# A change to a kernel

A Trainium2 kernel in raw Bass. Each change is traced through the code before it is run; then its result is given, and at the end why.

## The inputs

From the reference program:

~~~python
kernel_name = 'mk_gps_d1_gnn_r8_0906a6'
~~~

The reference program's inputs, by name, type and shape:

~~~text
x: float32 [12500, 256]
src: int32 [212500]
dst: int32 [212500]
L0_gnn_W1: float32 [256, 128]
L0_gnn_b1: float32 [128]
L0_gnn_W2: float32 [128, 256]
L0_gnn_b2: float32 [256]
L0_mix_W_qk: float32 [2, 256, 256]
L0_mix_b_qk: float32 [2, 256]
L0_mix_W_v: float32 [256, 256]
L0_mix_b_v: float32 [256]
L0_mix_gamma: float32 [256]
L0_mix_beta: float32 [256]
L0_ffn_attention_mask: float32 [8, 1, 1, 512]
L0_ffn_wr: float32 [256, 1]
L0_ffn_br: float32 [1]
L0_ffn_w1: float32 [256, 1024]
L0_ffn_b1: float32 [1024]
L0_ffn_w2: float32 [1024, 256]
L0_ffn_b2: float32 [256]
~~~

## The kernel

This version passes the check below. Parts that the changes do not touch are left out, as marked.

~~~python
import concourse.bass as bass
from concourse import mybir
from contextlib import ExitStack
import math
def gps_layer_kernel(nc, x, src, dst, W1, b1, W2, b2, W_qk, b_qk, W_v, b_v, gamma, beta, attention_mask, wr, br,
                     w1, fb1, w2, fb2, out):
    f32, bf16, i32, i16 = mybir.dt.float32, mybir.dt.bfloat16, mybir.dt.int32, mybir.dt.int16
    ALU, ACT, AX = mybir.AluOpType, mybir.ActivationFunctionType, mybir.AxisListType
    ds = bass.ds
    P = 128
    N, D = x.shape
    F = W1.shape[1]
    HID = w1.shape[1]
    E = src.shape[0]
    TILES = math.ceil(N / P)
    LAST = N - (TILES - 1) * P
    KD, KH = D // P, HID // P
    HALF = 8
    PAIR = 2 * HALF
    PAIRS = 4 * math.ceil(math.ceil(E / (PAIR * P)) / 4)
    SETS = 4
    ROW = PAIR * P
    CHUNKS = PAIRS * PAIR
    EDGES_IN_LAST = E - (PAIRS - 1) * ROW
    PAD_NODE = TILES * P - 1
    GROUP = 14
    GROUPS = TILES // GROUP
    KSEL = max(1, int(0.5 * N)) - 1
    EPS = 1e-5
# ... lines 30 to 32 left out
    with ctx:
        def sb(name, shape, dt=f32):
            return ctx.enter_context(nc.sbuf_tensor(name, shape, dt))
        def sem(name):
            return ctx.enter_context(nc.semaphore(name))
        table = [nc.dram_tensor(f"table{i}", [TILES * P, F], f32).ap() for i in range(2)]
        base_rows = nc.dram_tensor("base_rows", [TILES * P, D], f32).ap()
        xs = sb("xs", [P, TILES, D])
        acc = sb("acc", [P, TILES, F])
        src_idx = sb("src_idx", [P, CHUNKS + 2 * PAIR], i16)
        dst_of = sb("dst_of", [P, CHUNKS], i16)
        idx_now = sb("idx_now", [P, SETS, PAIR], i32)
        ident = sb("ident", [P, P])
        iota_n = sb("iota_n", [P, P])
# ... lines 47 to 50 left out
        wts = sb("wts", [P, TILES])
# ... lines 52 to 58 left out
        fb2row = sb("fb2row", [P, D])
        fb1col = sb("fb1col", [P, KH])
        brcol = sb("brcol", [P, 1])
        epscol = sb("epscol", [P, 1])
        drel = sb("drel", [P, HALF])
        sm = sb("sm", [P, 64])
        ARENA = 12000
        arena = sb("arena", [P, ARENA])
        at = [0]
        def carve(*dims, dt=f32, start=None):
            if start is not None:
                at[0] = start
            n = math.prod(dims)
            words = n if dt != bf16 else n // 2
            v = arena[:, at[0]:at[0] + words]
            at[0] += words
            assert at[0] <= ARENA, at[0]
            if dt != f32:
                v = v.bitcast(dt)
            names = " ".join("abcd"[:len(dims)])
            sizes = {"abcd"[i]: dims[i] for i in range(len(dims))}
            return v if len(dims) == 1 else v.rearrange(f"p ({names}) -> p {names}", **sizes)
        oh_r = carve(2, PAIR, P, dt=bf16, start=0)
        oh_q = carve(2, PAIR, TILES, dt=bf16)
        r_of = carve(CHUNKS)
        q_of = carve(CHUNKS)
        xnA = carve(2, D)
        xTA = carve(2, D)
        ring = carve(2 * PAIR, F, start=0)
        S = carve(HALF, P)
# ... lines 89 to 95 left out
        ET = carve(KD, P)
        En = carve(KD, P)
        Gs = carve(KD, D)
        GT = carve(KD, D)
# ... lines 100 to 110 left out
        H = carve(KH, P)
        prod = H[:, 0:2, :]
        ones_m = carve(P, start=0)
        lower = carve(P)
        cmp_ = carve(TILES)
        gt = carve(TILES)
        eq = carve(TILES)
        colsum = carve(TILES)
        before = carve(TILES)
        selw = carve(TILES)
        zer = carve(TILES)
        accf = acc[:, :, :].rearrange("p t f -> p (t f)")
# ... lines 123 to 126 left out
        HG = GROUP // 2
        STEPS = TILES // HG
        SLOTS = TILES * F // (HG * D)
        tail = accf.rearrange("p (s j d) -> p s j d", s=SLOTS, j=HG)
        rng = sm[:, 0:4]
        rng_i = sb("rng_i", [P, 4], i32)
        rrow = accf[0:1, 4 * ROW:4 * ROW + 20 * PAIRS].rearrange("p (r n) -> p r n", r=10)
        stats = sb("stats", [P, 6])
        stats2 = sb("stats2", [P, 2, 6])
        mv = sb("mv", [P, 2])
        statsA = sb("statsA", [P, GROUP, 6])
# ... lines 138 to 140 left out
        bank = [ctx.enter_context(nc.psum_tensor(f"bank{i}", [P, 512], f32)) for i in range(8)]
# ... lines 142 to 145 left out
        pDeg = bank[7]
# ... lines 147 to 152 left out
        s_const = sem("constants_made")
# ... lines 154 to 165 left out
        s_hAe = sem("h1_evacuated")
        s_oh = sem("one_hots_ready")
        s_ohu = sem("one_hots_used")
        s_sq = sem("sqrt_degrees_ready")
        s_scaled = sem("table1_tiles_ready")
        s_tab1 = sem("table1_written")
        s_ctl = sem("control_table_ready")
# ... lines 173 to 219 left out
        s_base = sem("base_rows_ready")
        s_basew = sem("base_rows_written")
        s_wd = sem("weighted_rows_ready")
        s_cnt = sem("selection_counts")
        s_sel = sem("selection_chain")
        s_tl = [sem(f"base_back{i}") for i in range(SLOTS)]
        s_to = [sem(f"sums_out{i}") for i in range(SLOTS)]
# ... lines 227 to 232 left out
        SMALL_LOADS = 14
        def row(ap, n=P):
            return ap.rearrange("(a n) -> a n", a=1).broadcast_to([n, ap.shape[0]])
        def bc(ap, shape):
            return ap.broadcast_to(shape)
        def read_control(eng, engine_type, g):
            _, words = nc.values_load_multi_w_load_instructions(
                ctl[0:1, ds(g, 1), 0:3].rearrange("p a c -> p (a c)"), engines=[engine_type], min_val=0,
                max_val=(1 << 31) - 1)
            words = [eng.snap(w) for w in words]
            def within(value, least, most):
                return eng.snap(nc.s_assert_within(
                    value, least, most, skip_runtime_bounds_check_because="the kernel's own control table holds no other"))
            batches = []
            for w in words[0:2]:
                lo = within((w >> 16) & 0xFF, 0, TILES - 1)
                hi = within(w >> 24, 1, TILES)
                batches.append((lo, hi, eng.snap(w & 0xFFFF)))
            rel = words[2]
            t0 = within(rel & 0x7F, 0, TILES - 1)
            f0 = eng.snap((rel >> 7) & 1)
            t1 = within((rel >> 8) & 0x7F, 0, TILES - 1)
            f1 = eng.snap((rel >> 15) & 1)
            return batches, (t0, f0), (t1, f1)
# ... lines 257 to 287 left out
            def load_base(i):
                if i >= SLOTS:
                    sp.wait_ge(s_to[i % SLOTS], 16)
                sp.dma_start(tail[:, i % SLOTS, :, :], base_t[:, i * HG:(i + 1) * HG, :]).then_inc(s_tl[i % SLOTS], 16)
# ... lines 292 to 342 left out
        def _(act):
# ... lines 344 to 356 left out
            for e in range(2):
                for b in range(PAIR // 4):
# ... lines 359 to 361 left out
                    to = (dst_of if e == 0 else src_idx)[:, 0:CHUNKS].rearrange("p (g c) -> p g c", c=PAIR)
                    act.activation(to[:, :, 4 * b:4 * b + 4], view, ACT.Copy).then_inc(s_eTe, 1)
            def tile_a(g, j, first):
                n = g * GROUP + j
                if not (first and j < 2):
                    act.wait_ge(s_TA, n - 1)
                act.activation(xnA[:, j % 2, :], xs[:, ds(n, 1), :].rearrange("p a d -> p (a d)"), ACT.Identity,
                               bias=nmr[:, ds(n, 1)], scale=rstd[:, ds(n, 1)]).then_inc(s_xnA, 1)
            def tile_b(g, j, first):
                n = g * GROUP + j
                act.wait_ge(s_TA, n + 1)
                if not (first and j < 2):
                    act.wait_ge(s_hA, n - 1)
                act.activation(xTA[:, j % 2, :], bank[2 + j % 2][:, 0:D], ACT.Copy).then_inc(s_TAe, 1)
            def tile_c(g, j):
                n = g * GROUP + j
                act.wait_ge(s_hA, n + 1)
                act.activation(acc[:, ds(n, 1), :].rearrange("p a d -> p (a d)"), bank[4 + j % 2][:, 0:F],
                               ACT.Copy).then_inc(s_hAe, 1)
            def group(g, first):
                act.wait_ge(s_mvA, g + 1)
                act.activation(rstd[:, ds(g * GROUP, GROUP)], ssq[:, :], ACT.Sqrt, bias=epscol[:, 0:1],
                               scale=1.0 / D).then_inc(s_sdA, 1)
                act.wait_ge(s_rstd, g + 1)
                for j in range(GROUP + 2):
                    if j < GROUP:
                        tile_a(g, j, first)
                    if 1 <= j <= GROUP:
                        tile_b(g, j - 1, first)
                    if j >= 2:
                        tile_c(g, j - 2)
            group(0, True)
            with act.Fori(1, GROUPS) as g:
                group(g, False)
            act.wait_ge(s_ohu, PAIRS)
            act.activation(dinv[:, :], pDeg[:, 0:TILES], ACT.Sqrt, bias=1.0).then_inc(s_sq, 1)
            act.wait_ge(s_scaled, 1)
            act.dma_start(Wk, W_qk[1].rearrange("(k p) e -> p k e", p=P)).then_inc(s_mz, 16)
# ... lines 400 to 402 left out
            def mix(t, n):
                act.wait_ge(s_mG, t + 1)
                act.activation(xn, xs[:, ds(t, 1), :].rearrange("p a d -> p (a d)"), ACT.Identity,
                               bias=nmr[:, ds(t, 1)], scale=rstd[:, ds(t, 1)]).then_inc(s_mxn, 1)
                act.wait_ge(s_mT, t + 1)
                act.activation(xT.rearrange("p k n -> p (k n)"), pT[:, 0:D], ACT.Copy).then_inc(s_mTe, 1)
# ... lines 409 to 427 left out
            with act.Fori(0, TILES) as t:
                act.activation(xnD, xs[:, ds(t, 1), :].rearrange("p a d -> p (a d)"), ACT.Identity,
                               bias=nmr[:, ds(t, 1)], scale=rstd[:, ds(t, 1)]).then_inc(s_dxn, 1)
                act.wait_ge(s_dT, t + 1)
                act.activation(T3.rearrange("p k n -> p (k n)"), pT[:, 0:3 * P], ACT.Copy).then_inc(s_dTe, 1)
# ... lines 433 to 442 left out
        def _(pe):
            pe.wait_ge(s_const, 3)
            for e in range(2):
                pe.wait_ge(s_rowsf, e + 1)
# ... lines 447 to 458 left out
                last = nc.tensor.transpose(bank[6][0:1, i * P:i * P + PAIRS], rng[0:PAIRS, i:i + 1],
                                           ident[0:PAIRS, 0:PAIRS])
            last.then_inc(s_rngT, 1)
            pe.wait_ge(s_small, 16 * 12)
            def transposes_a(g, j, first):
                n = g * GROUP + j
                pe.wait_ge(s_xnA, n + 1)
                if not (first and j < 2):
                    pe.wait_ge(s_TAe, n - 1)
                for k in range(KD):
                    last = nc.tensor.transpose(bank[2 + j % 2][:, k * P:(k + 1) * P],
                                               xnA[:, j % 2, k * P:(k + 1) * P], ident[:, :])
                last.then_inc(s_TA, 1)
            def h1_a(g, j, first):
                n = g * GROUP + j
                pe.wait_ge(s_TAe, n + 1)
                if not (first and j < 2):
                    pe.wait_ge(s_hAe, n - 1)
                for k in range(KD):
                    last = nc.tensor.matmul(bank[4 + j % 2][:, 0:F], xTA[:, j % 2, k * P:(k + 1) * P], gW1[:, k, :],
                                            start=(k == 0), stop=(k == KD - 1))
                last.then_inc(s_hA, 1)
            def group(g, first):
                for j in range(GROUP + 1):
                    if j < GROUP:
                        transposes_a(g, j, first)
                    if j >= 1:
                        h1_a(g, j - 1, first)
# ... lines 487 to 489 left out
            def degrees(gg, first, last_gg):
                for par in range(2):
                    pe.wait_ge(s_oh, gg * 2 + par + 1)
                    for c in range(PAIR):
                        last = nc.tensor.matmul(pDeg[:, 0:TILES], oh_r[:, par, c, :], oh_q[:, par, c, :],
                                                start=(first and par == 0 and c == 0),
                                                stop=(last_gg and par == 1 and c == PAIR - 1))
                    last.then_inc(s_ohu, 1)
                return last
            degrees(0, True, False)
            with pe.Fori(1, PAIRS // 2 - 1) as gg:
                degrees(gg, False, False)
            degrees(PAIRS // 2 - 1, False, True)
            pe.wait_ge(s_ctl, 1)
            def visit(layer, batch, gg, quarter, t):
                v = batch[2] + t
                h = quarter % 2
                pe.wait_ge(s_gath[layer][quarter], gg * (16 * HALF) + 16 * HALF)
                pe.wait_ge(s_fl[layer], v + 1)
                for k in range(HALF):
                    q = k // 4
                    if k % 4 == 0:
                        pe.wait_ge(s_S[layer][q], v + 1)
                    last = nc.tensor.matmul(visit_sum[h][:, 0:F], S[:, k, :], ring[:, quarter * HALF + k, :],
                                            start=(k == 0), stop=(k == HALF - 1))
                    if k == 3:
                        last.then_inc(s_Su[layer][0], 1)
                last.then_inc(s_sum[layer], 1)
            def other_visits(layer, batch, gg, quarter):
                lo, hi, _ = batch
                with pe.If(hi > lo + 1):
                    with pe.Fori(lo + 1, hi) as t:
                        visit(layer, batch, gg, quarter, t)
            def mix_1(t):
                pe.wait_ge(s_mxn, t + 1)
                for k in range(KD):
                    last = nc.tensor.transpose(pT[:, k * P:(k + 1) * P], xn[:, k * P:(k + 1) * P], ident[:, :])
                last.then_inc(s_mT, 1)
            def mix_keys(t):
                pe.wait_ge(s_mTe, t + 1)
                for e in range(KD):
                    for k in range(KD):
                        last = nc.tensor.matmul(pK[:, e * P:(e + 1) * P], Wk[:, k, e * P:(e + 1) * P], xT[:, k, :],
                                                start=(k == 0), stop=(k == KD - 1))
                last.then_inc(s_mK, 1)
            def mix_2(t):
                pe.wait_ge(s_mE, t + 1)
                for k in range(KD):
                    last = nc.tensor.transpose(pE[:, k * P:(k + 1) * P], ET[:, k, :], ident[:, :])
                last.then_inc(s_mET, 1)
            def mix_3(t):
                pe.wait_ge(s_mEe, t + 1)
                for k in range(KD):
                    last = nc.tensor.matmul(pG[:, k * D:(k + 1) * D], En[:, k, :], xn, start=True, stop=True)
                last.then_inc(s_mG, 1)
# ... lines 545 to 595 left out
            def ff_1(t):
                pe.wait_ge(s_dxn, t + 1)
                pe.wait_ge(s_aggs, t + 1)
                nc.tensor.transpose(pT[:, 0:P], aggs, ident[:, :])
                for k in range(KD):
                    last = nc.tensor.transpose(pT[:, (k + 1) * P:(k + 2) * P], xnD[:, k * P:(k + 1) * P], ident[:, :])
                last.then_inc(s_dT, 1)
            def ff_mixed(t):
                pe.wait_ge(s_dTe, t + 1)
                nc.tensor.matmul(pY1[:, 0:D], T3[:, 0, :], gW2[:, :], start=True, stop=False)
                for k in range(KD):
                    last = nc.tensor.matmul(pY1[:, 0:D], T3[:, k + 1, :], Pmix[:, k, :], start=False,
                                            stop=(k == KD - 1))
                last.then_inc(s_y1, 1)
            def ff_2(t):
                pe.wait_ge(s_ln, t + 1)
                for k in range(KD):
                    last = nc.tensor.transpose(pT[:, k * P:(k + 1) * P], ln[:, k * P:(k + 1) * P], ident[:, :])
                last.then_inc(s_lT, 1)
            def ff_hidden(t):
                pe.wait_ge(s_lTe, t + 1)
                for h in range(KH):
                    for k in range(KD):
                        last = nc.tensor.matmul(pH[h // 4][:, (h % 4) * P:(h % 4 + 1) * P],
                                                fw1[:, k, h * P:(h + 1) * P], T3[:, k, :],
                                                start=(k == 0), stop=(k == KD - 1))
                last.then_inc(s_h, 1)
            def ff_3(t):
                pe.wait_ge(s_H, t + 1)
                for h in range(KH):
                    last = nc.tensor.matmul(pY[:, 0:D], H[:, h, :], fw2[:, h, :], start=(h == 0), stop=(h == KH - 1))
                last.then_inc(s_y, 1)
            with pe.Fori(0, PAIRS // 2) as gg:
                for par in range(2):
                    g = gg * 2 + par
                    (b0, b1), (t0, f0), (t1, f1) = read_control(pe, mybir.EngineType.PE, g)
                    with pe.If(f1 > 0):
                        ff_3(t1)
                    with pe.If(f0 > 0):
                        ff_1(t0)
                    visit(1, b0, gg, 2 * par, b0[0])
                    with pe.If(f0 > 0):
                        ff_mixed(t0)
                    other_visits(1, b0, gg, 2 * par)
                    visit(1, b1, gg, 2 * par + 1, b1[0])
                    with pe.If(f0 > 0):
                        ff_2(t0)
# ... lines 643 to 651 left out
                ff_2(t)
                ff_hidden(t)
                ff_3(t)
            pe.wait_ge(s_sel, 2)
            for i in range(32):
                pe.wait_ge(s_sel, 4 + 4 * i)
                nc.tensor.matmul(bank[2][:, 0:1], ones_m, sm[:, 50:51], start=True, stop=True).then_inc(s_cnt, 1)
            pe.wait_ge(s_sel, 2 + 4 * 32 + 3)
            nc.tensor.matmul(bank[2][:, 0:TILES], ones_m, eq, start=True, stop=True)
            nc.tensor.matmul(bank[3][:, 0:TILES], lower, eq, start=True, stop=True)
            nc.tensor.matmul(bank[4][:, 0:1], ones_m, sm[:, 51:52], start=True, stop=True).then_inc(s_cnt, 1)
        @block.vector
        def _(dve):
            steps = [0]
            def link(ins):
                steps[0] += 1
                ins.then_inc(s_dve, 1)
                dve.wait_ge(s_dve, steps[0])
            dve.memset(epscol[:, :], EPS)
# ... lines 671 to 689 left out
                link(dve.tensor_copy(hi_r.rearrange("p (g h) -> p g h", h=2)[:, :, h],
                                     bank[6][0:1, (2 + h) * P:(2 + h) * P + PAIRS]))
            dve.memset(zero_r, 0.0)
            dve.memset(one_r, 1.0)
            link(dve.scalar_tensor_tensor(cnt_r, hi_r, 1.0, lo_r, ALU.add, ALU.subtract))
            link(dve.tensor_tensor_scan(vin_r, cnt_r, zero_r, 0.0, ALU.add, ALU.add))
            lo2 = lo_r.rearrange("p (g h) -> p g h", h=2)
            link(dve.tensor_tensor(m_r, lo2[:, :, 0], lo2[:, :, 1], ALU.min))
            link(dve.tensor_tensor_scan(done_r[:, ::-1], m_r[:, ::-1], m_r[:, ::-1], 1e9, ALU.min, ALU.min))
            link(dve.memset(rel_r, 0.0))
# ... lines 700 to 707 left out
            link(dve.tensor_scalar(hi_i, hi_r.rearrange("p (g h) -> p g h", h=2), 1.0, None, ALU.add))
            link(dve.tensor_scalar(hi_i, hi_i, 24, None, ALU.logical_shift_left))
            link(dve.tensor_tensor(wi, wi, hi_i, ALU.bitwise_or))
            tmp_r = rrow[:, 0, 0:PAIRS + 2]
            done_w = rrow[:, 1, 0:PAIRS + 1]
            link(dve.scalar_tensor_tensor(tmp_r, flag_r, 128.0, rel_r, ALU.mult, ALU.add))
            link(dve.scalar_tensor_tensor(done_w, tmp_r[:, 0:PAIRS + 1], 256.0, tmp_r[:, 1:PAIRS + 2], ALU.mult,
# ... lines 715 to 717 left out
            def stats_of_group(g):
# ... lines 719 to 726 left out
                dve.tensor_tensor(ssq[:, :], se, so, ALU.add)
                dve.tensor_tensor(dif[:, :], me, mo, ALU.subtract).then_inc(s_bn, 1)
                dve.wait_ge(s_bn, g * 3 + 2)
                dve.scalar_tensor_tensor(dif[:, :], dif[:, :], float(D) / 4, dif[:, :], ALU.mult, ALU.mult)\
# ... lines 731 to 737 left out
                dve.scalar_tensor_tensor(nmr[:, gs], mean2[:, :], -0.5, rstd[:, gs],
                                         ALU.mult, ALU.mult).then_inc(s_rstd, 1)
            with dve.Fori(0, GROUPS) as g:
                stats_of_group(g)
# ... lines 742 to 746 left out
            link(dve.tensor_copy(q_of, q_i))
            link(dve.tensor_copy(r_of, r_i))
            dve.wait_ge(s_const, 4)
            def one_hots(gg, first):
                for par in range(2):
                    if not first:
                        dve.wait_ge(s_ohu, gg * 2 + par - 1)
                    cols = ds(gg * (2 * PAIR) + par * PAIR, PAIR)
                    for to, of, width in ((oh_r, r_of, P), (oh_q, q_of, TILES)):
                        last = dve.tensor_tensor(
                            to[:, par, :, :], bc(iota_n[:, 0:width].rearrange("p (a n) -> p a n", a=1), [P, PAIR, width]),
                            bc(of[:, cols].rearrange("p (c a) -> p c a", a=1), [P, PAIR, width]), ALU.is_equal)
                    last.then_inc(s_oh, 1)
            one_hots(0, True)
            with dve.Fori(1, PAIRS // 2) as gg:
                one_hots(gg, False)
            dve.wait_ge(s_sq, 1)
            link(dve.reciprocal(dinv[:, :], dinv[:, :]))
            dve.wait_ge(s_hAe, TILES)
            for g in range(GROUPS):
                gs = slice(g * GROUP, (g + 1) * GROUP)
                dve.tensor_tensor(acc[:, gs, :], acc[:, gs, :],
                                  bc(dinv[:, gs].rearrange("p (t a) -> p t a", a=1), [P, GROUP, F]),
                                  ALU.mult).then_inc(s_scaled, 1)
            dve.wait_ge(s_eTe, 8)
            dve.tensor_copy(idx_now[:, 0:2, :], src_idx[:, 0:2 * PAIR].rearrange("p (a c) -> p a c", a=2))\
# ... lines 773 to 785 left out
            GROUPS_DONE = GROUPS
            def build(layer, batch, g, h, t):
                v = batch[2] + t
                done = GROUPS_DONE if layer == 0 else 0
                dve.tensor_scalar(drel[:, :], dst_of[:, ds(g * PAIR + h * HALF, HALF)], tile_base[:, ds(t, 1)], None,
                                  ALU.subtract).then_inc(s_drel[layer], 1)
                dve.wait_ge(s_drel[layer], v + (done + 1))
                for q in range(2):
                    if q == 0:
                        dve.wait_ge(s_Su[layer][0], v + 1)
                    else:
                        dve.wait_ge(s_fl[layer], v + 1)
                    dve.tensor_tensor(S[:, 4 * q:4 * q + 4, :],
                                      bc(iota_n[:, :].rearrange("p (a n) -> p a n", a=1), [P, 4, P]),
                                      bc(drel[:, 4 * q:4 * q + 4].rearrange("p (c a) -> p c a", a=1), [P, 4, P]),
                                      ALU.is_equal).then_inc(s_S[layer][q], 1)
            def add(layer, batch, h, t):
                v = batch[2] + t
                dve.wait_ge(s_sum[layer], v + 1)
                a = acc[:, ds(t, 1), :].rearrange("p a f -> p (a f)")
                dve.tensor_tensor(a, visit_sum[h][:, 0:F], a, ALU.add).then_inc(s_fl[layer], 1)
            def other_visits(layer, batch, g, h):
                lo, hi, _ = batch
                with dve.If(hi > lo + 1):
                    with dve.Fori(lo + 1, hi) as t:
                        build(layer, batch, g, h, t)
                        add(layer, batch, h, t)
                dve.sem_inc(s_free[layer], 1)
            def next_indices(layer, g):
                dve.tensor_copy(idx_now[:, ds((g + 2) % SETS, 1), :].rearrange("p a c -> p (a c)"),
                                src_idx[:, ds(g * PAIR + 2 * PAIR, PAIR)]).then_inc(s_idx[layer], 1)
            def finish_layer_1(t):
                a = acc[:, ds(t, 1), :].rearrange("p a f -> p (a f)")
                di = dinv[:, ds(t, 1)]
                dve.scalar_tensor_tensor(a, a, di, b1row[:, :], ALU.mult, ALU.add).then_inc(s_fin0, 1)
                dve.wait_ge(s_fin0, t + 1)
                dve.tensor_scalar(a, a, 0.0, di, ALU.max, ALU.mult).then_inc(s_fin, 1)
            def mix_1(t, n):
                k = [0]
                def step(ins):
                    k[0] += 1
                    ins.then_inc(s_mch, 1)
                    dve.wait_ge(s_mch, t * 5 + k[0])
# ... lines 829 to 837 left out
            def mix_3(t):
                dve.wait_ge(s_mE, t + 1)
                dve.tensor_tensor(sm[:, 18:20], sm[:, 18:20], sm[:, 22:24], ALU.mult).then_inc(s_mch2, 1)
                dve.wait_ge(s_mch2, t + 1)
                dve.tensor_tensor(sm[:, 18:20], sm[:, 18:20], sm[:, 26:28], ALU.add)
                dve.wait_ge(s_mG, t + 2)
                for k in range(KD):
                    last = dve.scalar_tensor_tensor(Gs[:, k, :], Gs[:, k, :], sm[:, 22 + k:23 + k],
                                                    pG[:, k * D:(k + 1) * D], ALU.mult, ALU.add)
                last.then_inc(s_mu, 1)
# ... lines 848 to 902 left out
            class Chain:
                PER = 7
                def __init__(self):
                    self.k = 0
                def step(self, t, ins):
                    self.k += 1
                    assert self.k <= Chain.PER
                    ins.then_inc(s_dch, 1)
                    dve.wait_ge(s_dch, t * Chain.PER + self.k)
            def ff_1(t, ch):
                ch.step(t, dve.tensor_scalar(aggs, acc[:, ds(t, 1), :].rearrange("p a f -> p (a f)"), dinv[:, ds(t, 1)],
                                             None, ALU.mult))
                dve.sem_inc(s_aggs, 1)
                ch.step(t, dve.tensor_tensor(x1, xs[:, ds(t, 1), :].rearrange("p a f -> p (a f)"), crow[:, :],
                                             ALU.add))
                dve.sem_inc(s_passed, 1)
            def ff_norm(t, ch):
                dve.wait_ge(s_y1, t + 1)
                ch.step(t, dve.tensor_tensor(x1, x1, pY1[:, 0:D], ALU.add))
                ch.step(t, dve.bn_stats(stats[:, :], x1))
                dve.sem_inc(s_passed, 1)
                dve.bn_aggr(mv[:, :], stats[:, :]).then_inc(s_var, 1)
                dve.wait_ge(s_sd, t + 1)
                ch.step(t, dve.reciprocal(sm[:, 41:42], sm[:, 40:41]))
                dve.tensor_scalar(ln, x1, mv[:, 0:1], sm[:, 41:42], ALU.subtract, ALU.mult).then_inc(s_ln, 1)
            def ff_route(t, ch):
                dve.wait_ge(s_ln, t + 1)
                dve.wait_ge(s_basew, t * 16 + 16)
                dve.tensor_tensor(base, x1, ln, ALU.add).then_inc(s_base, 1)
                dve.wait_ge(s_base, t + 1)
                ch.step(t, dve.tensor_tensor_reduce(out=x1, in0=ln, in1=wrrow[:, :], scale=1.0, scalar=0.0,
                                                    op0=ALU.mult, op1=ALU.add, accum_out=sm[:, 42:43]))
                ch.step(t, dve.tensor_tensor(sm[:, 43:44], sm[:, 42:43], brcol[:, :], ALU.add))
                dve.tensor_copy(wts[:, ds(t, 1)], sm[:, 43:44])
                assert ch.k == Chain.PER
            def ff_3(t):
                rows = xs[:, ds(t, 1), :].rearrange("p a f -> p (a f)")
                dve.wait_ge(s_y, t + 1)
                dve.tensor_tensor(rows, pY[:, 0:D], fb2row[:, :], ALU.add).then_inc(s_yb, 1)
                dve.wait_ge(s_yb, t + 1)
                dve.tensor_scalar(rows, rows, sm[:, 43:44], None, ALU.mult).then_inc(s_wd, 1)
            with dve.Fori(0, PAIRS) as g:
                (b0, b1), (t0, f0), (t1, f1) = read_control(dve, mybir.EngineType.DVE, g)
                ch = Chain()
                next_indices(1, g)
                build(1, b0, g, 0, b0[0])
                with dve.If(f0 > 0):
                    ff_1(t0, ch)
                with dve.If(f1 > 0):
                    ff_3(t1)
                add(1, b0, 0, b0[0])
                other_visits(1, b0, g, 0)
                build(1, b1, g, 1, b1[0])
                with dve.If(f0 > 0):
                    ff_norm(t0, ch)
                add(1, b1, 1, b1[0])
                other_visits(1, b1, g, 1)
# ... lines 960 to 967 left out
                ff_norm(t, ch)
                ff_route(t, ch)
                ff_3(t)
            n_sel = [0]
            def sel(ins):
                n_sel[0] += 1
                ins.then_inc(s_sel, 1)
                dve.wait_ge(s_sel, n_sel[0])
            key, cand, bits, msk = (sb_i for sb_i in (
                sm[:, 52:53].bitcast(i32), sm[:, 53:54].bitcast(i32), sm[:, 54:55].bitcast(i32),
                sm[:, 55:56].bitcast(i32)))
            dve.wait_ge(s_wd, TILES)
            dve.memset(ones_m, 1.0)
            dve.memset(zer, 0.0)
# ... lines 982 to 984 left out
            link(dve.tensor_tensor(lower, lower, ident[:, :], ALU.subtract))
            link(dve.tensor_scalar(sm[:, 57:58], lower[:, LAST:LAST + 1], 1.0, 3.0e38, ALU.subtract, ALU.mult))
            link(dve.tensor_tensor(wts[:, TILES - 1:TILES], wts[:, TILES - 1:TILES], lower[:, LAST:LAST + 1], ALU.mult))
            sel(dve.tensor_tensor(wts[:, TILES - 1:TILES], wts[:, TILES - 1:TILES], sm[:, 57:58], ALU.add))
            sel(dve.memset(key, 0))
            for i in range(32):
                b = 31 - i
                bit = (1 << b) if b < 31 else -(1 << 31)
                link(dve.tensor_scalar(cand, key, bit, None, ALU.bitwise_or))
                link(dve.tensor_scalar(msk, cand, 31, None, ALU.arith_shift_right))
                link(dve.tensor_scalar(msk, msk, 0x7FFFFFFF, -1, ALU.bitwise_and, ALU.bitwise_xor))
                sel(dve.tensor_tensor(bits, cand, msk, ALU.bitwise_xor))
                sel(dve.tensor_scalar(cmp_, wts[:, :], bits.bitcast(f32), 0.0, ALU.is_ge, ALU.add,
                                      accum_out=sm[:, 50:51]))
                dve.wait_ge(s_cnt, i + 1)
                sel(dve.tensor_scalar(sm[:, 58:59], bank[2][:, 0:1], float(KSEL), None, ALU.is_ge))
                link(dve.tensor_scalar(msk, sm[:, 58:59], -1.0, None, ALU.mult))
                link(dve.tensor_scalar(msk, msk, bit, None, ALU.bitwise_and))
                sel(dve.tensor_tensor(key, key, msk, ALU.bitwise_or))
            link(dve.tensor_scalar(msk, key, 31, None, ALU.arith_shift_right))
            link(dve.tensor_scalar(msk, msk, 0x7FFFFFFF, -1, ALU.bitwise_and, ALU.bitwise_xor))
            link(dve.tensor_tensor(bits, key, msk, ALU.bitwise_xor))
            thr = bits.bitcast(f32)
            sel(dve.tensor_scalar(gt, wts[:, :], thr, 0.0, ALU.is_gt, ALU.add, accum_out=sm[:, 51:52]))
            sel(dve.tensor_scalar(eq, wts[:, :], thr, None, ALU.is_equal))
            sel(dve.memset(colsum, 0.0))
            dve.wait_ge(s_cnt, 33)
            link(dve.tensor_copy(colsum, bank[2][:, 0:TILES]))
            link(dve.tensor_tensor_scan(before, colsum, zer, 0.0, ALU.add, ALU.add))
            link(dve.tensor_tensor(before, before, colsum, ALU.subtract))
# ... lines 1015 to 1025 left out
_INS = ['x', 'src', 'dst', 'L0_gnn_W1', 'L0_gnn_b1', 'L0_gnn_W2', 'L0_gnn_b2', 'L0_mix_W_qk', 'L0_mix_b_qk',
        'L0_mix_W_v', 'L0_mix_b_v', 'L0_mix_gamma', 'L0_mix_beta', 'L0_ffn_attention_mask', 'L0_ffn_wr', 'L0_ffn_br',
        'L0_ffn_w1', 'L0_ffn_b1', 'L0_ffn_w2', 'L0_ffn_b2']
_OUTS = [((12500, 256), 'float32')]
def kernel(**inputs):
# ... lines 1031 to 1036 left out
    for name in _INS:
        a = _np.ascontiguousarray(inputs[name])
        arrays[f"in_{name}_dram"] = a
        args.append(nc.dram_tensor(f"in_{name}_dram", a.shape, _mybir.dt.from_np(a.dtype), kind="ExternalInput").ap())
    for i, (shape, dtype) in enumerate(_OUTS):
        dt = _mybir.dt.from_np(_np.dtype(dtype))
        args.append(nc.dram_tensor(f"out_{i}_dram", shape, dt, kind="ExternalOutput").ap())
# ... lines 1044 to 1048 left out
~~~

## The check

Each version is built for the chip and then run in the instruction-level simulator with its race detector on. The run must end, and the outputs must be finite and agree with the reference within bounds. A version can fail by a data race, a semaphore race, a deadlock, NaN or inf, wrong values, a read of memory that it has not written, or a refusal by the build. The simulator fills memory that was never written with NaN and refuses most reads of bytes that still belong to an earlier tile.

## Change 1, to the kernel above

~~~diff
--- before.py
+++ after.py
@@ -18,6 +18,7 @@
     HALF = 8
     PAIR = 2 * HALF
     PAIRS = 4 * math.ceil(math.ceil(E / (PAIR * P)) / 4)
+    WIN = 4
     SETS = 4
     ROW = PAIR * P
     CHUNKS = PAIRS * PAIR
@@ -37,6 +38,8 @@
             return ctx.enter_context(nc.semaphore(name))
         table = [nc.dram_tensor(f"table{i}", [TILES * P, F], f32).ap() for i in range(2)]
         base_rows = nc.dram_tensor("base_rows", [TILES * P, D], f32).ap()
+        ident_b = sb("ident_b", [P, P], bf16)[:, :]
+        zeros_b = sb("zeros_b", [P, TILES + WIN], bf16)[:, :]
         xs = sb("xs", [P, TILES, D])
         acc = sb("acc", [P, TILES, F])
         src_idx = sb("src_idx", [P, CHUNKS + 2 * PAIR], i16)
@@ -59,6 +62,7 @@
         fb2row = sb("fb2row", [P, D])
         fb1col = sb("fb1col", [P, KH])
         brcol = sb("brcol", [P, 1])
+        wide = sb("wide", [1, 1], i32)
         epscol = sb("epscol", [P, 1])
         drel = sb("drel", [P, HALF])
         sm = sb("sm", [P, 64])
@@ -82,6 +86,7 @@
         oh_q = carve(2, PAIR, TILES, dt=bf16)
         r_of = carve(CHUNKS)
         q_of = carve(CHUNKS)
+        q_rel = carve(CHUNKS)
         xnA = carve(2, D)
         xTA = carve(2, D)
         ring = carve(2 * PAIR, F, start=0)
@@ -116,6 +121,14 @@
         gt = carve(TILES)
         eq = carve(TILES)
         colsum = carve(TILES)
+        BITS = 3
+        CAND = (1 << BITS) - 1
+        ROUNDS = [(b, min(BITS, 31 - b)) for b in range(0, 31, BITS)][::-1]
+        part = carve(CAND)
+        cand = carve(CAND)
+        steps_of = carve(len(ROUNDS), CAND)
+        reach = carve(CAND, TILES)
+        ws = carve(TILES)
         before = carve(TILES)
         selw = carve(TILES)
         zer = carve(TILES)
@@ -131,6 +144,9 @@
         rng = sm[:, 0:4]
         rng_i = sb("rng_i", [P, 4], i32)
         rrow = accf[0:1, 4 * ROW:4 * ROW + 20 * PAIRS].rearrange("p (r n) -> p r n", r=10)
+        low_row = rrow[:, 0, :]
+        ones_row = sb("ones_row", [1, P])
+        low_of = carve(2 * PAIRS, start=ARENA - 2 * PAIRS)
         stats = sb("stats", [P, 6])
         stats2 = sb("stats2", [P, 2, 6])
         mv = sb("mv", [P, 2])
@@ -166,6 +182,9 @@
         s_hAe = sem("h1_evacuated")
         s_oh = sem("one_hots_ready")
         s_ohu = sem("one_hots_used")
+        s_zero = sem("zeros_made")
+        s_deg = sem("degrees_summed")
+        s_low = sem("first_tiles_broadcast")
         s_sq = sem("sqrt_degrees_ready")
         s_scaled = sem("table1_tiles_ready")
         s_tab1 = sem("table1_written")
@@ -220,6 +239,7 @@
         s_base = sem("base_rows_ready")
         s_basew = sem("base_rows_written")
         s_wd = sem("weighted_rows_ready")
+        s_part = sem("selection_partials")
         s_cnt = sem("selection_counts")
         s_sel = sem("selection_chain")
         s_tl = [sem(f"base_back{i}") for i in range(SLOTS)]
@@ -393,7 +413,7 @@
             group(0, True)
             with act.Fori(1, GROUPS) as g:
                 group(g, False)
-            act.wait_ge(s_ohu, PAIRS)
+            act.wait_ge(s_deg, 1)
             act.activation(dinv[:, :], pDeg[:, 0:TILES], ACT.Sqrt, bias=1.0).then_inc(s_sq, 1)
             act.wait_ge(s_scaled, 1)
             act.dma_start(Wk, W_qk[1].rearrange("(k p) e -> p k e", p=P)).then_inc(s_mz, 16)
@@ -459,6 +479,9 @@
                 last = nc.tensor.transpose(bank[6][0:1, i * P:i * P + PAIRS], rng[0:PAIRS, i:i + 1],
                                            ident[0:PAIRS, 0:PAIRS])
             last.then_inc(s_rngT, 1)
+            pe.wait_ge(s_zero, 1)
+            nc.tensor.matmul(bank[6][:, 0:2 * PAIRS], ones_row[0:1, :], low_row, start=True, stop=True)\
+              .then_inc(s_low, 1)
             pe.wait_ge(s_small, 16 * 12)
             def transposes_a(g, j, first):
                 n = g * GROUP + j
@@ -495,12 +518,30 @@
                                                 start=(first and par == 0 and c == 0),
                                                 stop=(last_gg and par == 1 and c == PAIR - 1))
                     last.then_inc(s_ohu, 1)
-                return last
-            degrees(0, True, False)
-            with pe.Fori(1, PAIRS // 2 - 1) as gg:
-                degrees(gg, False, False)
-            degrees(PAIRS // 2 - 1, False, True)
+            def degrees_in_windows(gg):
+                for par in range(2):
+                    (b0, b1), _, _ = read_control(pe, mybir.EngineType.PE, gg * 2 + par)
+                    pe.wait_ge(s_oh, gg * 2 + par + 1)
+                    for c in range(PAIR):
+                        lo = (b0, b1)[c // HALF][0]
+                        last = nc.tensor.matmul(pDeg[:, ds(lo, WIN)], oh_r[:, par, c, :],
+                                                oh_q[:, par, c, 0:WIN], start=False, stop=False)
+                    last.then_inc(s_ohu, 1)
             pe.wait_ge(s_ctl, 1)
+            span = pe.value_load(wide[0:1, 0:1], min_val=0, max_val=TILES)
+            with pe.If(span < WIN):
+                pe.wait_ge(s_zero, 1)
+                nc.tensor.matmul(pDeg[:, 0:TILES + WIN], ident_b, zeros_b, start=True, stop=False)
+                with pe.Fori(0, PAIRS // 2) as gg:
+                    degrees_in_windows(gg)
+                nc.tensor.matmul(pDeg[:, 0:TILES + WIN], ident_b, zeros_b, start=False, stop=True).then_inc(s_deg, 1)
+            with pe.Else():
+                degrees(0, True, False)
+                with pe.Fori(1, PAIRS // 2 - 1) as gg:
+                    degrees(gg, False, False)
+                degrees(PAIRS // 2 - 1, False, True)
+                pe.wait_ge(s_ohu, PAIRS)
+                pe.sem_inc(s_deg, 1)
             def visit(layer, batch, gg, quarter, t):
                 v = batch[2] + t
                 h = quarter % 2
@@ -629,14 +670,14 @@
                 for par in range(2):
                     g = gg * 2 + par
                     (b0, b1), (t0, f0), (t1, f1) = read_control(pe, mybir.EngineType.PE, g)
+                    visit(1, b0, gg, 2 * par, b0[0])
                     with pe.If(f1 > 0):
                         ff_3(t1)
                     with pe.If(f0 > 0):
                         ff_1(t0)
-                    visit(1, b0, gg, 2 * par, b0[0])
+                    other_visits(1, b0, gg, 2 * par)
                     with pe.If(f0 > 0):
                         ff_mixed(t0)
-                    other_visits(1, b0, gg, 2 * par)
                     visit(1, b1, gg, 2 * par + 1, b1[0])
                     with pe.If(f0 > 0):
                         ff_2(t0)
@@ -652,11 +693,10 @@
                 ff_2(t)
                 ff_hidden(t)
                 ff_3(t)
-            pe.wait_ge(s_sel, 2)
-            for i in range(32):
-                pe.wait_ge(s_sel, 4 + 4 * i)
-                nc.tensor.matmul(bank[2][:, 0:1], ones_m, sm[:, 50:51], start=True, stop=True).then_inc(s_cnt, 1)
-            pe.wait_ge(s_sel, 2 + 4 * 32 + 3)
+            for i in range(1 + len(ROUNDS)):
+                pe.wait_ge(s_part, i + 1)
+                nc.tensor.matmul(bank[2][:, 0:CAND], ones_m, part, start=True, stop=True).then_inc(s_cnt, 1)
+            pe.wait_ge(s_part, 2 + len(ROUNDS))
             nc.tensor.matmul(bank[2][:, 0:TILES], ones_m, eq, start=True, stop=True)
             nc.tensor.matmul(bank[3][:, 0:TILES], lower, eq, start=True, stop=True)
             nc.tensor.matmul(bank[4][:, 0:1], ones_m, sm[:, 51:52], start=True, stop=True).then_inc(s_cnt, 1)
@@ -690,9 +730,16 @@
                 link(dve.tensor_copy(hi_r.rearrange("p (g h) -> p g h", h=2)[:, :, h],
                                      bank[6][0:1, (2 + h) * P:(2 + h) * P + PAIRS]))
             dve.memset(zero_r, 0.0)
-            dve.memset(one_r, 1.0)
+            dve.memset(ones_row[:, :], 1.0)
+            dve.memset(zeros_b, 0.0)
+            dve.wait_ge(s_const, 1)
+            dve.tensor_copy(ident_b, ident[:, :])
+            link(dve.memset(one_r, 1.0))
+            dve.sem_inc(s_zero, 1)
             link(dve.scalar_tensor_tensor(cnt_r, hi_r, 1.0, lo_r, ALU.add, ALU.subtract))
             link(dve.tensor_tensor_scan(vin_r, cnt_r, zero_r, 0.0, ALU.add, ALU.add))
+            link(dve.tensor_reduce(sm[0:1, 60:61], cnt_r, AX.X, ALU.max))
+            link(dve.tensor_scalar(wide[:, :], sm[0:1, 60:61], -1.0, None, ALU.add))
             lo2 = lo_r.rearrange("p (g h) -> p g h", h=2)
             link(dve.tensor_tensor(m_r, lo2[:, :, 0], lo2[:, :, 1], ALU.min))
             link(dve.tensor_tensor_scan(done_r[:, ::-1], m_r[:, ::-1], m_r[:, ::-1], 1e9, ALU.min, ALU.min))
@@ -708,7 +755,7 @@
             link(dve.tensor_scalar(hi_i, hi_r.rearrange("p (g h) -> p g h", h=2), 1.0, None, ALU.add))
             link(dve.tensor_scalar(hi_i, hi_i, 24, None, ALU.logical_shift_left))
             link(dve.tensor_tensor(wi, wi, hi_i, ALU.bitwise_or))
-            tmp_r = rrow[:, 0, 0:PAIRS + 2]
+            tmp_r = rrow[:, 3, 0:PAIRS + 2]
             done_w = rrow[:, 1, 0:PAIRS + 1]
             link(dve.scalar_tensor_tensor(tmp_r, flag_r, 128.0, rel_r, ALU.mult, ALU.add))
             link(dve.scalar_tensor_tensor(done_w, tmp_r[:, 0:PAIRS + 1], 256.0, tmp_r[:, 1:PAIRS + 2], ALU.mult,
@@ -747,19 +794,32 @@
             link(dve.tensor_copy(q_of, q_i))
             link(dve.tensor_copy(r_of, r_i))
             dve.wait_ge(s_const, 4)
-            def one_hots(gg, first):
+            dve.wait_ge(s_low, 1)
+            link(dve.tensor_copy(low_of, bank[6][:, 0:2 * PAIRS]))
+            link(dve.tensor_tensor(q_rel.rearrange("p (b k) -> p b k", k=HALF),
+                                   q_of.rearrange("p (b k) -> p b k", k=HALF),
+                                   bc(low_of.rearrange("p (b a) -> p b a", a=1), [P, 2 * PAIRS, HALF]), ALU.subtract))
+            def one_hots(gg, first, kinds):
                 for par in range(2):
                     if not first:
                         dve.wait_ge(s_ohu, gg * 2 + par - 1)
                     cols = ds(gg * (2 * PAIR) + par * PAIR, PAIR)
-                    for to, of, width in ((oh_r, r_of, P), (oh_q, q_of, TILES)):
+                    for to, of, width in kinds:
                         last = dve.tensor_tensor(
-                            to[:, par, :, :], bc(iota_n[:, 0:width].rearrange("p (a n) -> p a n", a=1), [P, PAIR, width]),
+                            to[:, par, :, 0:width], bc(iota_n[:, 0:width].rearrange("p (a n) -> p a n", a=1), [P, PAIR, width]),
                             bc(of[:, cols].rearrange("p (c a) -> p c a", a=1), [P, PAIR, width]), ALU.is_equal)
                     last.then_inc(s_oh, 1)
-            one_hots(0, True)
-            with dve.Fori(1, PAIRS // 2) as gg:
-                one_hots(gg, False)
+            both = ((oh_r, r_of, P), (oh_q, q_of, TILES))
+            in_windows = (both[0], (oh_q, q_rel, WIN))
+            span = dve.value_load(wide[0:1, 0:1], min_val=0, max_val=TILES)
+            with dve.If(span < WIN):
+                one_hots(0, True, in_windows)
+                with dve.Fori(1, PAIRS // 2) as gg:
+                    one_hots(gg, False, in_windows)
+            with dve.Else():
+                one_hots(0, True, both)
+                with dve.Fori(1, PAIRS // 2) as gg:
+                    one_hots(gg, False, both)
             dve.wait_ge(s_sq, 1)
             link(dve.reciprocal(dinv[:, :], dinv[:, :]))
             dve.wait_ge(s_hAe, TILES)
@@ -948,11 +1008,11 @@
                 build(1, b0, g, 0, b0[0])
                 with dve.If(f0 > 0):
                     ff_1(t0, ch)
-                with dve.If(f1 > 0):
-                    ff_3(t1)
                 add(1, b0, 0, b0[0])
                 other_visits(1, b0, g, 0)
                 build(1, b1, g, 1, b1[0])
+                with dve.If(f1 > 0):
+                    ff_3(t1)
                 with dve.If(f0 > 0):
                     ff_norm(t0, ch)
                 add(1, b1, 1, b1[0])
@@ -968,14 +1028,8 @@
                 ff_norm(t, ch)
                 ff_route(t, ch)
                 ff_3(t)
-            n_sel = [0]
-            def sel(ins):
-                n_sel[0] += 1
-                ins.then_inc(s_sel, 1)
-                dve.wait_ge(s_sel, n_sel[0])
-            key, cand, bits, msk = (sb_i for sb_i in (
-                sm[:, 52:53].bitcast(i32), sm[:, 53:54].bitcast(i32), sm[:, 54:55].bitcast(i32),
-                sm[:, 55:56].bitcast(i32)))
+            key, add_bits, rb = (sm[:, c:c + 1] for c in (52, 53, 54))
+            key_i, add_i, cand_i = key.bitcast(i32), add_bits.bitcast(i32), cand.bitcast(i32)
             dve.wait_ge(s_wd, TILES)
             dve.memset(ones_m, 1.0)
             dve.memset(zer, 0.0)
@@ -985,30 +1039,42 @@
             link(dve.tensor_tensor(lower, lower, ident[:, :], ALU.subtract))
             link(dve.tensor_scalar(sm[:, 57:58], lower[:, LAST:LAST + 1], 1.0, 3.0e38, ALU.subtract, ALU.mult))
             link(dve.tensor_tensor(wts[:, TILES - 1:TILES], wts[:, TILES - 1:TILES], lower[:, LAST:LAST + 1], ALU.mult))
-            sel(dve.tensor_tensor(wts[:, TILES - 1:TILES], wts[:, TILES - 1:TILES], sm[:, 57:58], ALU.add))
-            sel(dve.memset(key, 0))
-            for i in range(32):
-                b = 31 - i
-                bit = (1 << b) if b < 31 else -(1 << 31)
-                link(dve.tensor_scalar(cand, key, bit, None, ALU.bitwise_or))
-                link(dve.tensor_scalar(msk, cand, 31, None, ALU.arith_shift_right))
-                link(dve.tensor_scalar(msk, msk, 0x7FFFFFFF, -1, ALU.bitwise_and, ALU.bitwise_xor))
-                sel(dve.tensor_tensor(bits, cand, msk, ALU.bitwise_xor))
-                sel(dve.tensor_scalar(cmp_, wts[:, :], bits.bitcast(f32), 0.0, ALU.is_ge, ALU.add,
-                                      accum_out=sm[:, 50:51]))
-                dve.wait_ge(s_cnt, i + 1)
-                sel(dve.tensor_scalar(sm[:, 58:59], bank[2][:, 0:1], float(KSEL), None, ALU.is_ge))
-                link(dve.tensor_scalar(msk, sm[:, 58:59], -1.0, None, ALU.mult))
-                link(dve.tensor_scalar(msk, msk, bit, None, ALU.bitwise_and))
-                sel(dve.tensor_tensor(key, key, msk, ALU.bitwise_or))
-            link(dve.tensor_scalar(msk, key, 31, None, ALU.arith_shift_right))
-            link(dve.tensor_scalar(msk, msk, 0x7FFFFFFF, -1, ALU.bitwise_and, ALU.bitwise_xor))
-            link(dve.tensor_tensor(bits, key, msk, ALU.bitwise_xor))
-            thr = bits.bitcast(f32)
-            sel(dve.tensor_scalar(gt, wts[:, :], thr, 0.0, ALU.is_gt, ALU.add, accum_out=sm[:, 51:52]))
-            sel(dve.tensor_scalar(eq, wts[:, :], thr, None, ALU.is_equal))
-            sel(dve.memset(colsum, 0.0))
-            dve.wait_ge(s_cnt, 33)
+            link(dve.tensor_tensor(wts[:, TILES - 1:TILES], wts[:, TILES - 1:TILES], sm[:, 57:58], ALU.add))
+            link(dve.memset(part, 0.0))
+            for i, (b, n) in enumerate(ROUNDS):
+                for c in range((1 << n) - 1):
+                    dve.memset(steps_of[:, i, c:c + 1].bitcast(i32), (c + 1) << b)
+            link(dve.memset(key_i, 0))
+            link(dve.tensor_scalar(eq, wts[:, :], 0.0, 0.0, ALU.is_ge, ALU.add, accum_out=part[:, 0:1]))
+            dve.sem_inc(s_part, 1)
+            dve.wait_ge(s_cnt, 1)
+            link(dve.tensor_scalar(sm[:, 55:56], bank[2][:, 0:1], float(KSEL), None, ALU.is_ge))
+            link(dve.tensor_scalar(sm[:, 58:59], sm[:, 55:56], 2.0, -1.0, ALU.mult, ALU.add))
+            link(dve.tensor_scalar(sm[:, 56:57], sm[:, 55:56], float(KSEL - (N - KSEL + 1)), float(N - KSEL + 1),
+                                   ALU.mult, ALU.add))
+            link(dve.tensor_scalar(ws, wts[:, :], sm[:, 58:59], None, ALU.mult))
+            link(dve.tensor_tensor(ws[:, TILES - 1:TILES], ws[:, TILES - 1:TILES], lower[:, LAST:LAST + 1], ALU.mult))
+            link(dve.tensor_tensor(ws[:, TILES - 1:TILES], ws[:, TILES - 1:TILES], sm[:, 57:58], ALU.add))
+            for i, (b, n) in enumerate(ROUNDS):
+                m = (1 << n) - 1
+                link(dve.tensor_tensor(cand_i[:, 0:m], steps_of[:, i, 0:m].bitcast(i32), bc(key_i, [P, m]),
+                                       ALU.bitwise_or))
+                link(dve.tensor_tensor(reach[:, 0:m, :], bc(ws.rearrange("p (a t) -> p a t", a=1), [P, m, TILES]),
+                                       bc(cand[:, 0:m].rearrange("p (c a) -> p c a", a=1), [P, m, TILES]),
+                                       ALU.is_ge))
+                dve.tensor_reduce(part[:, 0:m], reach[:, 0:m, :], AX.X, ALU.add).then_inc(s_part, 1)
+                dve.wait_ge(s_cnt, i + 2)
+                link(dve.tensor_scalar(cand[:, 0:m], bank[2][:, 0:m], sm[:, 56:57], 0.0, ALU.is_ge, ALU.add,
+                                       accum_out=rb))
+                link(dve.tensor_scalar(add_i, rb, float(1 << b), None, ALU.mult))
+                link(dve.tensor_tensor(key_i, key_i, add_i, ALU.bitwise_or))
+            link(dve.tensor_scalar(key, key, sm[:, 58:59], None, ALU.mult))
+            thr = key
+            link(dve.tensor_scalar(gt, wts[:, :], thr, 0.0, ALU.is_gt, ALU.add, accum_out=sm[:, 51:52]))
+            link(dve.memset(colsum, 0.0))
+            link(dve.tensor_scalar(eq, wts[:, :], thr, None, ALU.is_equal))
+            dve.sem_inc(s_part, 1)
+            dve.wait_ge(s_cnt, 2 + len(ROUNDS))
             link(dve.tensor_copy(colsum, bank[2][:, 0:TILES]))
             link(dve.tensor_tensor_scan(before, colsum, zer, 0.0, ALU.add, ALU.add))
             link(dve.tensor_tensor(before, before, colsum, ALU.subtract))
~~~

### Trace

1. The hunks in order.
 - `WIN = 4`.
 - New SBUF: `ident_b`, `zeros_b` (TILES+4 columns, bf16), `wide` (one i32), `ones_row`.
 - Arena: `q_rel` goes in before `xnA`/`xTA`. `part`, `cand`, `steps_of`, `reach`, `ws` go in after `colsum`. `low_of` sits at the arena's end.
 - Semaphores: `s_zero`, `s_deg`, `s_low`, `s_part`.
 - ACT waits for `s_deg` instead of `s_ohu`.
 - PE: a broadcast of `low_row` into bank 6; windowed degrees in bank 7 under an If; a new order of the FFN pieces; 12 selection counts instead of 32.
 - DVE: builds the constants and `wide`, moves `tmp_r` to row 3, computes `q_rel`, builds narrow one-hots, moves `ff_3` later, and runs a radix-8 selection.

2. Numbers. N = 12500 gives TILES = 98, LAST = 84, GROUPS = 7, KSEL = 6249. D = 256, and F = 128 since `aggs` is transposed as one 128-column block. SBUF grows by 256 + 204 + 4 + 512 bytes, under 1 KiB, and the total cannot be formed.

3. Who writes `ident_b`, `zeros_b` and `ones_row`? DVE does, ahead of `link(dve.memset(one_r, 1.0))`, then `dve.sem_inc(s_zero, 1)`. The DVE queue is strict FIFO and the link waits for the last write, so the sequencer-only increment is not early. Is `ident` ready at `s_const >= 1`? Its increments are left out. However, DVE has already read PE's range transposes from bank 6. PE issued those after `pe.wait_ge(s_const, 3)` and used `ident` in them, so `ident` is complete.

4. Bank 6. PE's `matmul(bank[6][:, 0:2 * PAIRS], ones_row, low_row, ...)` overwrites what DVE copied into `lo_r`. The copies are linked before `s_zero`, and PE waits for it. Width: PAIRS <= 128 by the `rng[0:PAIRS]` transposes, so at most 256 columns of 512. DVE reads it after `dve.wait_ge(s_low, 1)`, while phase A uses banks 2 to 5. The PE wait cannot cycle: DVE needs only `s_rngT` and `s_const`, both earlier.

5. Does anything overwrite `low_row` before PE reads it? The old `tmp_r` used row 0 and now uses row 3. `done_w` is row 1. The row assignment is left out. Ten row-sized names exist for ten rows, and `tmp_r` is written after the words are built, when the count rows are no longer read by any printed line. ACT's `tile_c` overwrites `acc` only after `s_hA`, from PE matmuls that follow the broadcast; PE completes matmuls in order.

6. Window width. `cnt_r = hi + 1 - lo`; its max minus 1 is max(hi - lo), written to `wide` as an integer. `span < 4` means each tile offset is in 0..3, which matches WIN. Largest slice: lo = 97 gives columns 97..100, inside the 102 zeroed ones. `lo` is batch `c // HALF`. `q_rel` subtracts `low_of[b]` for b = chunk // 8, the same batch 2g + h, so they agree.

7. PSUM bits. The first matmul, `start=True`, zeros all 102 columns and sets their bits. Each windowed matmul has `start=False` and adds. The Trainium skill's PSUM page says that a flagless write accumulates where the bit is set. The last adds zero and increments `s_deg`. No other `start=True` touches bank 7 between them. In the Else arm, PE waits for `s_ohu` = PAIRS before `sem_inc(s_deg, 1)`. Exactly one arm runs, so ACT's `s_deg >= 1` has one source.

8. Branch agreement. PE and DVE read the same `wide`. PE reads it after `s_ctl`, which DVE's control build precedes; DVE reads after its own links. Does waiting for `s_ctl` before degrees cycle? The printed table building comes before `stats_of_group` and the one-hots, so it needs no degrees. In the loop PE waits `s_oh >= 2gg+par+1` and DVE waits `s_ohu >= 2gg+par-1`: two buffers, as before. For gg = 1, par = 0, DVE waits 1, released by the first par 0. The narrow one-hot writes `[:, par, :, 0:4]`, exactly what PE reads.

9. Arena. `q_rel` shifts `xnA`/`xTA` upward, and later users of that space come after `s_scaled`, which follows `s_hAe >= TILES`. `low_of` is last and its reader is linked before the one-hots. Where `q_i`/`r_i` lie is left out and stays open. The selection carves sum to 256 + 7*98 + 7 + 7 + 77 + 686 + 98 = 1817 words, within the ring's 4096, whose reads finished before `s_wd` = TILES.

10. FFN order, possible deadlock. DVE: build b0, ff_1(t0), add b0, others, build b1, ff_3(t1), ff_norm(t0), add b1. PE: visit b0, ff_3(t1), ff_1(t0), others, ff_mixed(t0), visit b1, ff_2. DVE add b0 needs only visit b0. PE ff_1 needs `s_aggs`, given before add b0. Other visits alternate once PE passes ff_3/ff_1, which wait on ACT's H and `xnD`. DVE ff_3 needs `s_y`, already issued by PE. ff_norm needs ff_mixed, which precedes visit b1. Visit b1 needs build b1, which precedes ff_3. No cycle in the printed lines; part of ACT's FFN loop is left out.

11. FFN order, data. ff_3(t1) reads `sm[:, 43:44]`; ff_norm(t0) does not write it, and ff_route comes later. `x1` is not touched by ff_3. `pY` is now read later. Can PE overwrite it? The next ff_3 waits for `s_H`, behind `s_ln` from ff_norm, which follows DVE's ff_3. ff_mixed was never ordered behind DVE's ff_3, so that pair is unchanged. Visit b1 into `visit_sum[1]` is newly concurrent with the `pY` read; the bank names are left out, but `pH` (2), `pT`, `pY1`, `pY` and two sums fit in eight banks.

12. Selection counts. ROUNDS has 11 entries: b = 30 (n = 1), 27, ..., 0. PE waits `s_part` 1..12, then 13. DVE gives 1, then 11, then 1 = 13. `s_cnt` is waited at 1, 2..12, 13; PE gives 12 + 1. `part` and bank 2 are each reused only after the opposite signal. In round b = 30 only column 0 is new and the other six hold the memset zeros.

13. Selection arithmetic. Count of w >= 0 against 6249 picks the sign. For negatives the target is N - KSEL + 1 = 6252, the same element counted from the other side. Padding rows get -3e38 in `ws` after the sign. `reach` has shape [P, m, 98] and reduces over X to [P, m]. The satisfied candidates are a prefix, so `rb` is the digit. `rb * 2^b` has at most three significant bits, exact in fp32 and below 2^31; the OR runs on raw bits. The step memsets likewise have at most three significant bits. Candidates become NaN patterns only if the key's bits 30..24 are all set, i.e. a threshold near 1e38. The final `key * ±1` is exact.

14. `sel` and the increments of `s_sel` are gone. Printed waits on `s_sel` in PE are removed too; whether the left-out tail uses either cannot be read. The printed final lines use `link`.

15. Weighing: no printed line fails. The riskiest new access is the windowed accumulation into `pDeg[:, ds(lo, WIN)]`, closed by the 102-column `start=True` zero matmul and `span < WIN`. The remaining risk lies in left-out arena and bank assignments. The forecast is a pass.

Verdict before the run: it passes the check (chance of passing: 77 in 100).

### Result

The version passed the check.

## Why change 1 passed

A near version produced NaN or inf:

~~~text
NonfiniteError: arena has 75264 nan elements, 85.71428571428571%
~~~

From that version to this one (the hunks that bear on the fault; 4 others are left out):

~~~diff
--- before.py
+++ after.py
@@ -1047,6 +1043,6 @@
             link(dve.memset(part, 0.0))
             for i, (b, n) in enumerate(ROUNDS):
-                for c in range(CAND):
-                    dve.memset(steps_of[:, i, c:c + 1].bitcast(i32), ((c + 1) << b) if c + 1 < (1 << n) else 0x7FFFFFFF)
+                for c in range((1 << n) - 1):
+                    dve.memset(steps_of[:, i, c:c + 1].bitcast(i32), (c + 1) << b)
             link(dve.memset(key_i, 0))
             link(dve.tensor_scalar(eq, wts[:, :], 0.0, 0.0, ALU.is_ge, ALU.add, accum_out=part[:, 0:1]))
@@ -1061,10 +1057,13 @@
             link(dve.tensor_tensor(ws[:, TILES - 1:TILES], ws[:, TILES - 1:TILES], sm[:, 57:58], ALU.add))
             for i, (b, n) in enumerate(ROUNDS):
-                link(dve.tensor_tensor(cand_i, steps_of[:, i, :].bitcast(i32), bc(key_i, [P, CAND]), ALU.bitwise_or))
-                link(dve.tensor_tensor(reach, bc(ws.rearrange("p (a t) -> p a t", a=1), [P, CAND, TILES]),
-                                       bc(cand.rearrange("p (c a) -> p c a", a=1), [P, CAND, TILES]), ALU.is_ge))
-                dve.tensor_reduce(part, reach, AX.X, ALU.add).then_inc(s_part, 1)
+                m = (1 << n) - 1
+                link(dve.tensor_tensor(cand_i[:, 0:m], steps_of[:, i, 0:m].bitcast(i32), bc(key_i, [P, m]),
+                                       ALU.bitwise_or))
+                link(dve.tensor_tensor(reach[:, 0:m, :], bc(ws.rearrange("p (a t) -> p a t", a=1), [P, m, TILES]),
+                                       bc(cand[:, 0:m].rearrange("p (c a) -> p c a", a=1), [P, m, TILES]),
+                                       ALU.is_ge))
+                dve.tensor_reduce(part[:, 0:m], reach[:, 0:m, :], AX.X, ALU.add).then_inc(s_part, 1)
                 dve.wait_ge(s_cnt, i + 2)
-                link(dve.tensor_scalar(cand, bank[2][:, 0:CAND], sm[:, 56:57], 0.0, ALU.is_ge, ALU.add,
+                link(dve.tensor_scalar(cand[:, 0:m], bank[2][:, 0:m], sm[:, 56:57], 0.0, ALU.is_ge, ALU.add,
                                        accum_out=rb))
                 link(dve.tensor_scalar(add_i, rb, float(1 << b), None, ALU.mult))
~~~

The easiest place to break is the radix selection, which compares raw integer patterns as fp32. `BITS = 3` gives seven candidate columns, but the first round (b = 30) has n = 1 and only one real candidate.

The near version filled the spare columns with `0x7FFFFFFF`, an fp32 NaN pattern, and compared all seven. Its message counts 75264 NaN elements at 85.714 %, so the operand has 87808 = 128 x 7 x 98 elements, and the NaNs are 128 x 6 x 98. That matches `cand` broadcast to `[P, CAND, TILES]` in round b = 30, with six of seven columns NaN. The message names only the arena, so the instruction is inferred from these counts.

Here `m = (1 << n) - 1` limits the memsets, the OR, the compare, the reduce and the threshold test to real candidates. Round b = 30 compares only 1 << 30, which is 2.0. The unwritten `steps_of` and `cand` columns are not read, and `part` keeps the zeros of `link(dve.memset(part, 0.0))` for the PE's seven-column matmul. Later rounds could form a NaN or inf pattern only if bits 30 to 23 were all set, far above these weights. The rule comes from the message: the checker refuses a NaN operand even where the compare result would be harmless.

On a chip. No chip run of this version is shown, and a pass in the simulator leaves that open.

The trace in hindsight. The forecast was right. Steps 12 and 13 decided it: step 12 sees that only column 0 is live in round b = 30 and that the other `part` columns are zeros, and step 13 asks when a candidate becomes a NaN pattern. Recounting gives 11 rounds, 13 for both `s_part` and `s_cnt`, 1817 arena words and 6252, all as the trace has them. Steps 5, 9, 10, 11 and 14 rested partly on left-out lines: the row assignment, the place of `q_i`/`r_i`, part of ACT's FFN loop, the bank names and the tail's use of `sel`. The pass settles those doubts for the simulator only.

To carry over. When a selection compares integer bit patterns as fp32 and one digit is narrower than the others, check that unused candidate columns are neither filled with a NaN pattern nor read. Check also that what the full-width matmul reads there was written finite.
